# A change to a kernel

A Trainium2 kernel in raw Bass. Each change is traced through the code before it is run; then its result is given, and at the end why.

## The inputs

The reference program's inputs, by name, type and shape:

~~~text
x: float32 [128, 64, 384]
adj: float32 [128, 64, 64]
L0_gnn_Wl: float32 [2, 384, 384]
L0_gnn_bl: float32 [2, 384]
L0_gnn_Ws: float32 [2, 384, 384]
L0_gnn_bs: float32 [2, 384]
L0_gnn_Wr: float32 [2, 384, 384]
L0_gnn_br: float32 [2, 384]
L0_gnn_ln_w: float32 [2, 384]
L0_gnn_ln_b: float32 [2, 384]
L1_gnn_W_left: float32 [384, 384]
L1_gnn_b_left: float32 [384]
L1_gnn_W_self: float32 [384, 384]
L1_gnn_b_self: float32 [384]
L1_gnn_W_right: float32 [384, 384]
L1_gnn_b_right: float32 [384]
L1_gnn_gamma: float32 [384]
L1_gnn_beta: float32 [384]
~~~

## The kernel

This version passes the check below. Parts that the changes do not touch are left out, as marked.

~~~python
import concourse.bass as bass
from concourse import mybir
from contextlib import ExitStack
F32 = mybir.dt.float32
F32R = mybir.dt.float32r
ALU = mybir.AluOpType
ACT = mybir.ActivationFunctionType
AX = mybir.AxisListType
P = 128
NODES = 64
D = 384
CH = D // P
DX = D + 2
TILES = 64
PAIRS = TILES // 2
PHASES = 3
STEPS = PHASES * PAIRS
SCALE = float(D) ** -0.5
LN_EPS = 1e-5
GNN_EPS = 1e-12
GUARD = 1e-10
WARM_UP = 3
HI, LO = 0, 1
LEFT, RIGHT, SELF = 0, 1, 2
ROW_GAMMA, ROW_BETA, ROW_LEFT, ROW_RIGHT, ROW_SELF = range(5)
PIECES = 3 * CH
Q = 32
QUARTERS = P // Q
RUN = 2 * CH * Q
PASSES = ((HI, HI), (HI, LO), (LO, HI))
HALVES = (slice(0, NODES), slice(NODES, P))
class Step:
    def __init__(self, phase, half, parity):
        self.half, self.parity = half, parity
        self.n = 2 * half + parity
        self.phase = self.n // PAIRS if isinstance(half, int) else phase
        self.g = self.n - PAIRS * self.phase
        self.bounded = self.phase != 1
        self.normal = self.n - (PAIRS if self.phase == 2 else 0)
    def before_bounded(self):
        return self.normal if self.bounded else PAIRS
    def ahead(self, k):
        parity = self.parity + k
        return Step(self.phase, self.half + parity // 2, parity % 2)
    def exists(self):
        return not isinstance(self.n, int) or 0 <= self.n < STEPS
    def tile(self, k):
        return 2 * self.n + k
    def slot(self, k):
        return bass.ds(2 * self.g + k, 1)
def at_least(eng, sem, value):
    if not isinstance(value, int) or value > 0:
        eng.wait_ge(sem, value)
PIECES_IN = {1: 2, PAIRS - 4: 1, PAIRS - 3: 2, PAIRS - 2: 2, PAIRS - 1: 2}
def pieces_of(s):
    if not isinstance(s.n, int) or s.phase + 1 == PHASES or s.g not in PIECES_IN:
        return []
    first = sum(count for g, count in PIECES_IN.items() if g < s.g)
    return [(s.phase + 1, first + i) for i in range(PIECES_IN[s.g])]
def walk(eng, body):
    for phase in range(PHASES):
        first, last = phase * PAIRS // 2, (phase + 1) * PAIRS // 2 - 1
        body(Step(phase, first, 0))
        body(Step(phase, first, 1))
        with eng.Fori(first + 1, last - 1) as half:
            body(Step(phase, half, 0))
            body(Step(phase, half, 1))
        for half in (last - 1, last):
            body(Step(phase, half, 0))
            body(Step(phase, half, 1))
def adj_gnn_program(nc, x, adj, weights, vectors, identity, triangles, out):
    x_pairs = x.rearrange("(g k p) d -> g p k d", k=2, p=P)
    out_pairs = out.rearrange("(g k p) d -> g p k d", k=2, p=P)
    squares = nc.dram_tensor("squares", (2, P, QUARTERS, RUN), F32, kind="Internal").ap()
    ctx = ExitStack()
    with ctx:
        def sb(name, shape, dt=F32):
            return ctx.enter_context(nc.sbuf_tensor(name, shape, dt))
        def bank(name):
            return ctx.enter_context(nc.psum_tensor(name, [P, 512], F32))
        def sem(name):
            return ctx.enter_context(nc.semaphore(name))
# ... lines 83 to 85 left out
        vector_rows = sb("vector_rows", [P, 2, 5 * D + 2])
        ident_r = sb("ident_r", [P, P], F32R)
        tri = sb("tri", [P, 5, NODES])
        nodes = sb("nodes", [P, 2 * D])
        turned = sb("turned", [P, QUARTERS, RUN])
        node_t = sb("node_t", [P, 2, 2, CH, 2, P], F32R)
        side_parts = sb("side_parts", [P, 2, 2, DX], F32R)
        score = sb("score", [P, 2, NODES])
        edge = sb("edge", [P, 2, NODES])
        cross = sb("cross", [P, 2, P], F32R)
        own_edge = sb("own_edge", [P, 2, NODES])
        edge_block = sb("edge_block", [P, 2, 2, P])
        attn_t = sb("attn_t", [P, 2, 2, 2, P], F32R)
        adj_in = sb("adj_in", [P, 2, NODES])
        context = sb("context", [P, 2, D])
        row_max = sb("row_max", [P, 2], F32R)
        max_bias = sb("max_bias", [P, 2])
        max_diag = sb("max_diag", [P, 2, NODES], F32R)
        same_graph = sb("same_graph", [P, P], F32R)
        total = sb("total", [P, 2, 2])
# ... lines 106 to 112 left out
        in_stats = sb("in_stats", [P, 2, 6])
        in_moments = sb("in_moments", [P, 2, 2])
        in_spread = sb("in_spread", [P, 2])
        in_rstd = sb("in_rstd", [P, 2])
        in_shift = sb("in_shift", [P, 2])
        scalars = sb("scalars", [P, 8])
        minus_half, ln_eps, gate = scalars[:, 0:2], scalars[:, 2:4], scalars[:, 4:8]
        ident = ident_r[:, :].bitcast(F32)
        first_raw = rows[:, TILES - PIECES:TILES]
        side_bank = [[bank("left_bank0"), bank("left_bank1")], [bank("right_bank0"), bank("right_bank1")]]
        context_bank = [bank("context_bank0"), bank("context_bank1")]
        score_bank = bank("score_bank")
        edge_bank = bank("edge_bank")
        first_bank = [edge_bank, score_bank]
        max_rows = edge_bank[:, 0:2 * NODES].rearrange("p (k i) -> p k i", k=2)
        score_copy = cross[:, :, 0:NODES]
        scores4 = score_bank[:, :].rearrange("p (k a j) -> p k a j", k=2, a=2)
        source = nodes[:, :].rearrange("p (k d) -> p k d", k=2)
        source_blocks = nodes[:, :].rearrange("p (n q y) -> p q n y", q=QUARTERS, y=Q)
        moved = nodes[:, :].rearrange("p (a e) -> p a e", a=QUARTERS)
        moved_rows = nodes[:, :].rearrange("p (a n r) -> p n a r", a=QUARTERS, r=Q)
        identity_in = sem("identity_in")
        triangles_in = sem("triangles_in")
        piece_in = [sem("piece_in0"), sem("piece_in1")]
        bias_rows_in = [sem("bias_rows_in0"), sem("bias_rows_in1")]
        norm_rows_in = [sem("norm_rows_in0"), sem("norm_rows_in1")]
        x_in = [sem("x_in0"), sem("x_in1")]
        residual_in = [sem("residual_in0"), sem("residual_in1")]
        adj_arrived = sem("adj_arrived")
        out_written = [sem("out_written0"), sem("out_written1")]
        consts_set = sem("consts_set")
# ... lines 144 to 151 left out
        in_stats_done = sem("in_stats_done")
        in_stats_raw = sem("in_stats_raw")
        in_spread_done = sem("in_spread_done")
        in_rstd_done = sem("in_rstd_done")
        in_shift_done = sem("in_shift_done")
        source_ready = sem("source_ready")
        nodes_turned = sem("nodes_turned")
        squares_out = sem("squares_out")
        nodes_in = sem("nodes_in")
        first_moved = sem("first_moved")
        first_rounded = sem("first_rounded")
        node_hi = sem("node_hi")
        node_lo = sem("node_lo")
        scored = sem("scored")
        cross_copied = sem("cross_copied")
        cross_turned = sem("cross_turned")
        score_summed = sem("score_summed")
        max_done = sem("max_done")
        max_placed = sem("max_placed")
        max_bias_done = sem("max_bias_done")
        max_spread = sem("max_spread")
        total_done = sem("total_done")
        shift_done = sem("shift_done")
        exp_done = sem("exp_done")
        edge_done = sem("edge_done")
        own_done = sem("own_done")
        diag_done = sem("diag_done")
        den_done = sem("den_done")
        den_sq_done = sem("den_sq_done")
        blocks_placed = sem("blocks_placed")
        attn_hi = sem("attn_hi")
        attn_lo = sem("attn_lo")
# ... lines 184 to 199 left out
        def vector_row(phase, v, extra=0):
            return vector_rows[:, phase % 2, v * D:(v + 1) * D + extra]
        def node_rows(s, part):
            return node_t[:, s.parity, :, :, part].rearrange("p k c (a r) -> p (k c) a r", r=Q)
        def piece_part(phase, i, part):
            return weight[:, phase % 2, i // CH, i % CH, part]
        block = ctx.enter_context(nc.Block())
        @block.sync
        def _(sp):
            def load_x(s):
                at_least(sp, in_stats_done, 2 * s.n - 2)
                sp.dma_start(rows[:, bass.ds(2 * s.g, 2), :],
                             x_pairs[bass.ds(s.g, 1)].rearrange("g p k d -> p (g k) d")).then_inc(x_in[s.parity], 16)
            def load_residual(s):
                at_least(sp, post_done, s.tile(0) - 2)
                sp.dma_start(rows[:, bass.ds(2 * s.g, 2), :],
                             x_pairs[bass.ds(s.g, 1)].rearrange("g p k d -> p (g k) d")).then_inc(residual_in[s.parity], 16)
            def load_adj(s):
                at_least(sp, edge_done, s.n)
                sp.dma_start(adj_in[:, :, :], adj[:, bass.ds(2 * s.g, 2), :]).then_inc(adj_arrived, 16)
            def load_piece(phase, i):
                n = (phase - 1) * PIECES + i
                at_least(sp, piece_lo, n - 1)
                sp.dma_start(piece[:, n % 2], weights[phase, i]).then_inc(piece_in[n % 2], 16)
            def load_bias_rows(phase):
                if phase > 1:
                    for side in (LEFT, RIGHT):
                        sp.wait_ge(side_seeded[side], 2 * PAIRS * (phase - 1))
                    sp.wait_ge(self_seeded, 2 * PAIRS * (phase - 1))
                sp.dma_start(vector_rows[:, phase % 2, ROW_LEFT * D:(ROW_SELF + 1) * D].rearrange("p (v d) -> p v d", d=D),
                             vectors[phase, ROW_LEFT:ROW_SELF + 1].partition_broadcast(P)).then_inc(bias_rows_in[phase % 2], 16)
            def load_norm_rows(phase):
                if phase > 1:
                    sp.wait_ge(post_done, 2 * PAIRS * (phase - 1))
                sp.dma_start(vector_rows[:, phase % 2, ROW_GAMMA * D:(ROW_BETA + 1) * D].rearrange("p (v d) -> p v d", d=D),
                             vectors[phase, ROW_GAMMA:ROW_BETA + 1].partition_broadcast(P)).then_inc(norm_rows_in[phase % 2], 16)
            def store(s):
                at_least(sp, post_done, s.tile(2))
                sp.dma_start(out_pairs[bass.ds(s.g, 1)].rearrange("g p k d -> p (g k) d"), rows[:, bass.ds(2 * s.g, 2), :])\
                  .then_inc(out_written[s.parity], 16)
            def write_squares(s):
                sp.dma_start(squares[s.parity], turned[:, :, :]).then_inc(squares_out, 16)
            def read_squares(s):
                for q in range(QUARTERS):
                    sp.dma_start(moved[q * Q:(q + 1) * Q], squares[s.parity].rearrange("(a y) q e -> q y a e", y=Q)[q])\
                      .then_inc(nodes_in, 16)
            def body(s):
                prev, nxt, after, third, fourth = s.ahead(-1), s.ahead(1), s.ahead(2), s.ahead(3), s.ahead(4)
                first = isinstance(s.n, int) and s.n == 0
                if fourth.exists() and fourth.phase == 0 and not first:
                    load_x(fourth)
                if nxt.exists() and not first:
                    load_adj(nxt)
                for phase, i in pieces_of(s):
                    load_piece(phase, i)
                if s.phase == 1:
                    load_residual(s)
                if isinstance(s.n, int) and s.g == PAIRS - 3 and s.phase + 1 < PHASES:
                    load_bias_rows(s.phase + 1)
                    load_norm_rows(s.phase + 1)
                if third.exists():
                    sp.wait_ge(nodes_turned, third.n - 1)
                elif after.exists():
                    sp.wait_ge(node_lo, after.n)
                    sp.wait_ge(squares_out, 16 * (after.n - 1))
# ... lines 265 to 270 left out
            def load_first(w):
                sp.dma_start(first_raw[:, w * CH:(w + 1) * CH], weights[0, w * CH:(w + 1) * CH].rearrange("c p e -> p c e"))\
                  .then_inc(first_in[w], 16)
            def load_first_bias(w):
                sp.dma_start(vector_row(0, ROW_LEFT + w), vectors[0, ROW_LEFT + w].partition_broadcast(P)).then_inc(first_bias_in[w], 16)
# ... lines 276 to 288 left out
            load_norm_rows(0)
            load_x(Step(0, 2, 0))
            sp.wait_ge(nodes_turned, 1)
            write_squares(Step(0, 1, 0))
            walk(sp, body)
            final = Step(2, STEPS // 2 - 1, 1)
            for k in range(2):
                sp.wait_ge(post_done, final.tile(k) + 1)
                sp.dma_start(out_pairs[final.g, :, k], rows[:, 2 * final.g + k]).then_inc(out_written[final.parity], 16)
            sp.wait_ge(out_written[0], 16 * PAIRS // 2)
            sp.wait_ge(out_written[1], 16 * (PAIRS // 2 + 1))
        @block.tensor
        def _(pe):
            def transpose_first(s):
                at_least(pe, score_summed, 2 * s.n)
                for k in range(2):
                    pe.wait_ge(source_ready, s.tile(k) + 1)
                    for c in range(CH):
                        mm = nc.tensor.transpose(first_bank[k][:, c * P:(c + 1) * P], source[:, k, c * P:(c + 1) * P], ident)
                    mm.then_inc(first_moved, 1)
            def scores(s):
                pe.wait_ge(node_hi, s.n + 1)
                pe.wait_ge(node_lo, s.n + 1)
                at_least(pe, score_summed, 2 * s.n)
                for k in range(2):
                    for c in range(CH):
                        t = node_t[:, s.parity, k, c].rearrange("p a r -> p (a r)")
                        mm = nc.tensor.matmul(score_bank[:, k * 256:(k + 1) * 256], t[:, 0:P], t,
                                              start=(k == 0 and c == 0), stop=(c == CH - 1), skip_group_check=True)
                mm.then_inc(scored, 1)
            def turn_cross(s):
                pe.wait_ge(cross_copied, s.n + 1)
                for k in range(2):
                    mm = nc.tensor.matmul(score_bank[:, k * 256:k * 256 + P], cross[:, k], ident_r[:, :],
                                          start=False, stop=True, skip_group_check=True)
                mm.then_inc(cross_turned, 1)
            def spread_max(s):
                pe.wait_ge(max_placed, s.n + 1 - PAIRS)
                nc.tensor.matmul(edge_bank[:, 0:2 * NODES], same_graph[:, :], max_diag[:, :, :].rearrange("p k i -> p (k i)"),
                                 start=True, stop=True).then_inc(max_spread, 1)
            def project(s, k, w, bank, done, within=None):
                for c in range(CH):
                    if c == CH - 1 and within is not None:
                        within()
                    weights_split(s, k, w, c)
                    for a, b in PASSES:
                        mm = nc.tensor.matmul(bank[:, 0:D], node_t[:, s.parity, k, c, a], weight[:, s.phase % 2, w, c, b],
                                              start=False, stop=(c, a) == (CH - 1, LO), skip_group_check=True)
                        if (c, a) == (CH - 1, LO):
                            mm.then_inc(done, 1)
            def weights_split(s, k, w, c):
                if isinstance(s.n, int) and s.g == 0 and k == 0:
                    if s.phase == 0:
                        pe.wait_ge(first_lo[w], c + 1)
                    else:
                        pe.wait_ge(piece_lo, (s.phase - 1) * PIECES + w * CH + c + 1)
            def project_side(s, k, side, within=None):
                pe.wait_ge(node_hi, s.n + 1)
                pe.wait_ge(node_lo, s.n + 1)
                pe.wait_ge(side_seeded[side], s.tile(k) + 1)
                project(s, k, side, side_bank[side][k], side_product[side], within=within)
            def project_self(s, k, within=None):
                pe.wait_ge(self_seeded, s.tile(k) + 1)
                project(s, k, SELF, context_bank[k], self_product, within=within)
            def weigh(s, k):
                pe.wait_ge(attn_hi, s.n + 1)
                pe.wait_ge(attn_lo, s.n + 1)
                pe.wait_ge(self_scaled, s.tile(k) + 1)
                for side in (RIGHT, LEFT):
                    pe.wait_ge(side_hi[side], s.tile(k) + 1)
                    pe.wait_ge(side_lo[side], s.tile(k) + 1)
                    for a, b in PASSES:
                        mm = nc.tensor.matmul(context_bank[k][:, 0:DX], attn_t[:, a, k, 1 - side], side_parts[:, side, b],
                                              start=False, stop=(side == LEFT and a == LO), skip_group_check=True)
                mm.then_inc(context_product, 1)
            def first_step(s):
                nxt = s.ahead(1)
                project_side(s, 0, RIGHT)
                scores(s)
                project_side(s, 0, LEFT, within=lambda: turn_cross(s))
                project_side(s, 1, RIGHT)
                transpose_first(nxt)
                project_side(s, 1, LEFT)
                project_self(s, 0)
                scores(nxt)
                weigh(s, 0)
                project_self(s, 1, within=lambda: turn_cross(nxt))
            def body(s):
                if isinstance(s.n, int) and s.n == 0:
                    return first_step(s)
                prev, nxt = s.ahead(-1), s.ahead(1)
                project_side(s, 0, RIGHT)
# ... lines 381 to 389 left out
                weigh(s, 0)
                project_side(s, 1, LEFT, within=(lambda: spread_max(nxt)) if nxt.exists() and not nxt.bounded else None)
                project_self(s, 1)
            def open_bank(bank):
                return nc.tensor.matmul(bank[:, :], zeros[:, 0:P], zeros, start=True, stop=True)
            def keep_busy(count):
                for _ in range(count):
                    nc.tensor.matmul(context_bank[1][:, :], zeros[:, 0:P], zeros, start=False, stop=False, skip_group_check=True)
            zeros = attn_t[:, HI].rearrange("p k u r -> p (k u r)")
            pe.wait_ge(zeros_set, 1)
            for k in range(2):
                open_bank(side_bank[RIGHT][k])
                open_bank(side_bank[LEFT][k])
                mm = open_bank(context_bank[k])
            mm.then_inc(banks_open, 1)
            keep_busy(3)
            pe.wait_ge(ident_rounded, 1)
            start = Step(0, 0, 0)
            transpose_first(start)
            keep_busy(6)
            walk(pe, body)
            weigh(Step(2, STEPS // 2 - 1, 1), 1)
        @block.scalar
        def _(act):
            def fill_source(s, k):
                if isinstance(s.n, int) and s.n in (1, 2):
                    act.wait_ge(first_moved, 2 * s.n)
                elif isinstance(s.n, int) and s.n == 3:
                    act.wait_ge(nodes_turned, 1)
                elif not isinstance(s.n, int) or s.n > 3:
                    act.wait_ge(node_lo, s.n - 1)
                if s.phase == 1:
                    nc.scalar.activation(source[:, k:k + 1], rows[:, s.slot(k)], ACT.Relu).then_inc(source_ready, 1)
                else:
                    act.wait_ge(in_shift_done, s.normal + 1)
                    nc.scalar.activation(source[:, k:k + 1], rows[:, s.slot(k)], ACT.Relu, bias=in_shift[:, k:k + 1],
                                         scale=in_rstd[:, k:k + 1]).then_inc(source_ready, 1)
            def split_nodes(s):
                act.wait_ge(nodes_in, 16 * QUARTERS * (s.n - 1))
                nc.scalar.activation(node_rows(s, HI), moved_rows, ACT.Copy).then_inc(node_hi, 1)
            def split_first_nodes(s):
                for k in range(2):
                    act.wait_ge(first_moved, s.tile(k) + 1)
                    nc.scalar.activation(node_t[:, s.parity, k, :, HI], first_bank[k][:, 0:D].rearrange("p (c r) -> p c r", c=CH), ACT.Copy)\
                      .then_inc(first_rounded if k == 0 else node_hi, 1)
            def copy_cross(s):
                act.wait_ge(scored, s.n + 1)
                at_least(act, score_summed, 2 * s.n)
                nc.scalar.activation(cross[:, :, :], scores4[:, :, 1, :], ACT.Copy).then_inc(cross_copied, 1)
            def totals(s):
                act.wait_ge(max_bias_done, s.n + 1 - PAIRS)
                act.wait_ge(den_done, s.tile(0) - 2)
                for k in range(2):
                    nc.scalar.activation(score_copy[:, k], score[:, k], ACT.Exp, bias=max_bias[:, k:k + 1], scale=SCALE,
                                         accum_out=total[:, s.parity, k:k + 1]).then_inc(total_done, 1)
            def exponentials(s):
                if not s.bounded:
                    act.wait_ge(shift_done, s.n + 1 - PAIRS)
                    nc.scalar.activation(score[:, :, :], score[:, :, :], ACT.Exp, scale=SCALE).then_inc(exp_done, 2)
                    return
                act.wait_ge(score_summed, 2 * s.n + 2)
                at_least(act, den_done, s.tile(0) - 2)
                for k in range(2):
                    nc.scalar.activation(score[:, k], score[:, k], ACT.Exp, scale=SCALE,
                                         accum_out=total[:, s.parity, k:k + 1]).then_inc(exp_done, 1)
            def split_edges(s):
                act.wait_ge(blocks_placed, s.n + 1)
                at_least(act, context_product, s.tile(0))
                nc.scalar.activation(attn_t[:, HI].rearrange("p k u r -> p (k u r)"), edge_block[:, :, :, :].rearrange("p k u r -> p (k u r)"),
                                     ACT.Copy).then_inc(attn_hi, 1)
            def bias_row_here(s, k, w):
                if isinstance(s.n, int) and s.g == 0 and k == 0:
                    act.wait_ge(first_bias_in[w] if s.phase == 0 else bias_rows_in[s.phase % 2], 16)
            def seed_side(s, k, side):
                bias_row_here(s, k, side)
                at_least(act, side_lo[side], s.tile(k) - 1)
                nc.scalar.activation(side_bank[side][k][:, 0:D], vector_row(s.phase, ROW_LEFT + side), ACT.Copy)\
                  .then_inc(side_seeded[side], 1)
            def split_side(s, k, side):
                act.wait_ge(side_product[side], s.tile(k) + 1)
                at_least(act, context_product, s.tile(k))
                nc.scalar.activation(side_parts[:, side, HI, 0:D], side_bank[side][k][:, 0:D], ACT.Copy).then_inc(side_hi[side], 1)
            def seed_self(s, k):
                bias_row_here(s, k, SELF)
                at_least(act, centred, s.tile(k) - 1)
                nc.scalar.activation(context_bank[k][:, 0:DX], vector_row(s.phase, ROW_SELF, 2), ACT.Copy)\
                  .then_inc(self_seeded, 1)
            def scale_self(s, k):
                act.wait_ge(self_product, s.tile(k) + 1)
                act.wait_ge(diag_done, s.n + 1)
                nc.scalar.activation(context_bank[k][:, 0:DX], context_bank[k][:, 0:DX], ACT.Identity,
                                     scale=diag[:, s.parity, k:k + 1]).then_inc(self_scaled, 1)
            def split_piece(phase, i):
                n = (phase - 1) * PIECES + i
                act.wait_ge(piece_in[n % 2], 16 * (n // 2 + 1))
                nc.scalar.activation(piece_part(phase, i, HI), piece[:, n % 2], ACT.Copy).then_inc(piece_hi, 1)
            def split_first(w):
                act.wait_ge(first_in[w], 16)
                for i in range(w * CH, (w + 1) * CH):
                    nc.scalar.activation(piece_part(0, i, HI), first_raw[:, i], ACT.Copy).then_inc(first_hi[w], 1)
            def first_step(s):
                nxt, second, third = s.ahead(1), s.ahead(2), s.ahead(3)
# ... lines 492 to 515 left out
            def body(s):
                if isinstance(s.n, int) and s.n == 0:
                    return first_step(s)
                nxt, third = s.ahead(1), s.ahead(3)
                pieces = pieces_of(s)
# ... lines 521 to 540 left out
                seed_self(s, 1)
                if nxt.exists() and nxt.bounded:
                    exponentials(nxt)
                if nxt.exists() and not nxt.bounded:
                    totals(nxt)
                if nxt.exists():
                    seed_side(nxt, 0, RIGHT)
                split_side(s, 1, LEFT)
                if nxt.exists() and not nxt.bounded:
                    exponentials(nxt)
                if len(pieces) > 1:
# ... lines 552 to 554 left out
                scale_self(s, 1)
            act.wait_ge(identity_in, 16)
            nc.scalar.activation(ident_r[:, :], context[:, 0, 0:P], ACT.Copy).then_inc(ident_rounded, 1)
            start = Step(0, 0, 0)
            fill_source(start, 0)
            fill_source(start, 1)
            act.wait_ge(banks_open, 1)
            seed_side(start, 0, RIGHT)
            split_first_nodes(start)
# ... lines 564 to 566 left out
            split_first(LEFT)
            walk(act, body)
        @block.vector
        def _(dve):
            def input_stats(s, k):
                if s.phase == 0:
                    dve.wait_ge(x_in[s.parity], 16 * (s.half + 1))
                at_least(dve, in_rstd_done, s.normal)
                nc.vector.bn_stats(in_stats[:, k], rows[:, s.slot(k)]).then_inc(in_stats_raw, 1)
            def gather_input(s, k):
                dve.wait_ge(in_stats_raw, 2 * s.normal + k + 1)
                nc.vector.memset(gate[:, k:k + 1], 0.0)
                nc.vector.bn_aggr(in_moments[:, k], in_stats[:, k]).then_inc(in_stats_done, 1)
            def input_shift(s):
                dve.wait_ge(in_rstd_done, s.normal + 1)
                at_least(dve, source_ready, s.tile(0))
                nc.vector.scalar_tensor_tensor(in_shift[:, :], in_moments[:, :, 0], -1.0, in_rstd[:, :],
                                               ALU.mult, ALU.mult).then_inc(in_shift_done, 1)
            def turn_nodes(s):
                dve.wait_ge(source_ready, s.tile(2))
                at_least(dve, squares_out, 16 * (s.n - 2))
                nc.vector.transpose(turned[:, :, :], source_blocks).then_inc(nodes_turned, 1)
            def split_nodes(s):
                dve.wait_ge(node_hi, s.n + 1)
                nc.vector.tensor_tensor(node_rows(s, LO), moved_rows, node_rows(s, HI).bitcast(F32), ALU.subtract).then_inc(node_lo, 1)
            def split_first_nodes(s):
                for k in range(2):
                    if k == 0:
                        dve.wait_ge(first_rounded, s.n + 1)
                    else:
                        dve.wait_ge(node_hi, s.n + 1)
                    mm = nc.vector.tensor_tensor(node_t[:, s.parity, k, :, LO],
                                                 first_bank[k][:, 0:D].rearrange("p (c r) -> p c r", c=CH),
                                                 node_t[:, s.parity, k, :, HI].bitcast(F32), ALU.subtract)
                mm.then_inc(node_lo, 1)
            def sum_scores(s):
                dve.wait_ge(cross_turned, s.n + 1)
                for h, half in enumerate(HALVES):
                    nc.vector.tensor_tensor(score[half], scores4[half, :, 0, h * NODES:(h + 1) * NODES],
                                            cross[half, :, h * NODES:(h + 1) * NODES].bitcast(F32),
                                            ALU.add).then_inc(score_summed, 1)
            def row_maximum(s):
                dve.wait_ge(score_summed, 2 * s.n + 2)
                nc.vector.tensor_reduce(row_max[:, :], score[:, :, :], op=ALU.max, axis=AX.X).then_inc(max_done, 1)
            def place_max(s):
                dve.wait_ge(max_done, s.n + 1 - PAIRS)
                nc.vector.tensor_tensor(max_diag[:, :, :], tri[:, 4:5, :].to_broadcast([P, 2, NODES]),
                                        row_max[:, :].bitcast(F32).unsqueeze(2).to_broadcast([P, 2, NODES]), ALU.mult).then_inc(max_placed, 1)
                nc.vector.scalar_tensor_tensor(max_bias[:, :], row_max[:, :].bitcast(F32), 2 * SCALE, minus_half[:, :],
                                               ALU.mult, ALU.mult).then_inc(max_bias_done, 1)
            def shift_scores(s):
                dve.wait_ge(max_spread, s.n + 1 - PAIRS)
                dve.wait_ge(total_done, 2 * (s.n + 1 - PAIRS))
                nc.vector.tensor_tensor(score[:, :, :], score[:, :, :], max_rows, ALU.subtract).then_inc(shift_done, 1)
            def mask_edges(s):
                dve.wait_ge(exp_done, 2 * s.n + 2)
                dve.wait_ge(adj_arrived, 16 * (s.n + 1))
                at_least(dve, blocks_placed, s.n)
                at_least(dve, own_done, s.n)
                nc.vector.tensor_tensor(edge[:, :, :], score[:, :, :], adj_in[:, :, :], ALU.mult).then_inc(edge_done, 1)
            def denominator(s, k):
                dve.wait_ge(context_product, s.tile(k) + 1)
                dve.wait_ge(exp_done, 2 * s.n + 2)
                at_least(dve, den_sq_done, s.n)
                nc.vector.scalar_tensor_tensor(den[:, k:k + 1], total[:, s.parity, k:k + 1], GUARD, context_bank[k][:, D:D + 1],
                                               ALU.mult, ALU.add).then_inc(den_done, 1)
            def diagonal(s):
                dve.wait_ge(own_done, s.n + 1)
                nc.vector.tensor_reduce(diag[:, s.parity], own_edge[:, :, :], op=ALU.add, axis=AX.X).then_inc(diag_done, 1)
            def squared_denominator(s):
                dve.wait_ge(den_done, s.tile(2))
                at_least(dve, spread_done, s.n)
                nc.vector.tensor_tensor(den_sq[:, :], den[:, :], den[:, :], ALU.mult).then_inc(den_sq_done, 1)
            def split_first(w):
                for i in range(CH):
                    dve.wait_ge(first_hi[w], i + 1)
                    nc.vector.tensor_tensor(piece_part(0, w * CH + i, LO), first_raw[:, w * CH + i],
                                            piece_part(0, w * CH + i, HI).bitcast(F32), ALU.subtract).then_inc(first_lo[w], 1)
            def split_edges(s):
                dve.wait_ge(attn_hi, s.n + 1)
                nc.vector.tensor_tensor(attn_t[:, LO].rearrange("p k u r -> p (k u r)"),
                                        edge_block[:, :, :, :].rearrange("p k u r -> p (k u r)"),
                                        attn_t[:, HI].rearrange("p k u r -> p (k u r)").bitcast(F32),
                                        ALU.subtract).then_inc(attn_lo, 1)
            def split_side(s, k, side):
                dve.wait_ge(side_hi[side], s.tile(k) + 1)
                nc.vector.tensor_tensor(side_parts[:, side, LO, 0:D], side_bank[side][k][:, 0:D],
                                        side_parts[:, side, HI, 0:D].bitcast(F32), ALU.subtract).then_inc(side_lo[side], 1)
            def context_stats(s, k):
                dve.wait_ge(context_product, s.tile(k) + 1)
                nc.vector.bn_stats(stats[:, k], context_bank[k][:, 0:D]).then_inc(stats_done, 1)
            def gather_moments(s, k):
                dve.wait_ge(stats_done, s.tile(k) + 1)
                nc.vector.memset(gate[:, 2 + k:3 + k], 0.0)
                nc.vector.bn_aggr(moments[:, k], stats[:, k]).then_inc(moments_done, 1)
            def spreads(s):
                dve.wait_ge(moments_done, s.tile(2))
                dve.wait_ge(den_sq_done, s.n + 1)
                nc.vector.scalar_tensor_tensor(spread[:, :], den_sq[:, :], GNN_EPS, moments[:, :, 1],
                                               ALU.mult, ALU.add).then_inc(spread_done, 1)
            def centre(s, k):
                if isinstance(s.n, int) and s.g == 0:
                    dve.wait_ge(norm_rows_in[s.phase % 2], 16 * (s.phase // 2 + 1))
                dve.wait_ge(moments_done, s.tile(k) + 1)
                at_least(dve, post_done, s.tile(k) - 1)
                nc.vector.scalar_tensor_tensor(context[:, k], context_bank[k][:, 0:D], moments[:, k, 0:1],
                                               vector_row(s.phase, ROW_GAMMA),
                                               ALU.subtract, ALU.mult).then_inc(centred, 1)
            def norm(s, k):
                dve.wait_ge(rstd_done, s.n + 1)
                dve.wait_ge(centred, s.tile(k) + 1)
                to, done = (rows[:, s.slot(k)], post_done) if s.phase == 0 else (context[:, k:k + 1], normed)
                nc.vector.scalar_tensor_tensor(to, context[:, k:k + 1], rstd[:, k:k + 1],
                                               vector_row(s.phase, ROW_BETA).unsqueeze(1),
                                               ALU.mult, ALU.add).then_inc(done, 1)
            def residual(s, k):
                dve.wait_ge(normed, s.tile(k) + 1 - 2 * PAIRS)
                if s.phase == 1:
                    dve.wait_ge(residual_in[s.parity], 16 * (s.half + 1 - PAIRS // 2))
                nc.vector.scalar_tensor_tensor(rows[:, s.slot(k)], context[:, k:k + 1], 0.0, rows[:, s.slot(k)], ALU.max, ALU.add).then_inc(post_done, 1)
            def gather_stats(s):
                input_stats(s, 0)
                input_stats(s, 1)
                gather_input(s, 0)
                gather_input(s, 1)
            def first_step(s):
                nxt, second, third, fourth = s.ahead(1), s.ahead(2), s.ahead(3), s.ahead(4)
                split_side(s, 0, RIGHT)
                sum_scores(s)
                split_side(s, 0, LEFT)
                mask_edges(s)
                gather_stats(second)
                split_first(SELF)
                split_first_nodes(nxt)
                input_shift(second)
                diagonal(s)
                split_edges(s)
                gather_stats(third)
                turn_nodes(second)
                input_shift(third)
                split_side(s, 1, RIGHT)
                split_side(s, 1, LEFT)
                sum_scores(nxt)
                context_stats(s, 0)
                denominator(s, 0)
                turn_nodes(third)
                gather_moments(s, 0)
                mask_edges(nxt)
                centre(s, 0)
                gather_stats(fourth)
                input_shift(fourth)
            def body(s):
                if isinstance(s.n, int) and s.n == 0:
                    return first_step(s)
                prev, nxt, third, fourth = s.ahead(-1), s.ahead(1), s.ahead(3), s.ahead(4)
                diagonal(s)
                if nxt.exists():
                    split_nodes(nxt)
                if prev.exists():
                    context_stats(prev, 1)
                    denominator(prev, 1)
                split_side(s, 0, RIGHT)
                if prev.exists():
                    gather_moments(prev, 1)
                    squared_denominator(prev)
                    spreads(prev)
                if third.exists():
                    turn_nodes(third)
                split_side(s, 0, LEFT)
                split_edges(s)
                if prev.exists():
                    centre(prev, 1)
                if fourth.exists() and fourth.bounded:
                    input_stats(fourth, 0)
                    input_stats(fourth, 1)
                if prev.exists():
                    norm(prev, 0)
                if nxt.exists():
                    sum_scores(nxt)
                if nxt.exists() and not nxt.bounded:
                    row_maximum(nxt)
                    place_max(nxt)
                if fourth.exists() and fourth.bounded:
                    gather_input(fourth, 0)
                    gather_input(fourth, 1)
                if prev.exists() and prev.phase > 0:
                    residual(prev, 0)
                split_side(s, 1, RIGHT)
                if prev.exists():
                    norm(prev, 1)
                context_stats(s, 0)
                denominator(s, 0)
                if nxt.exists() and nxt.bounded:
                    mask_edges(nxt)
                gather_moments(s, 0)
                if fourth.exists() and fourth.bounded:
                    input_shift(fourth)
                if nxt.exists() and not nxt.bounded:
                    shift_scores(nxt)
                if prev.exists() and prev.phase > 0:
                    residual(prev, 1)
                centre(s, 0)
                if nxt.exists() and not nxt.bounded:
                    mask_edges(nxt)
                split_side(s, 1, LEFT)
            start = Step(0, 0, 0)
            nc.vector.memset(attn_t[:, HI].bitcast(F32), 0.0).then_inc(zeros_set, 1)
            for h, half in enumerate(HALVES):
                nc.vector.memset(same_graph[half, half].bitcast(F32), 1.0)
                nc.vector.memset(same_graph[half, HALVES[1 - h]].bitcast(F32), 0.0)
            nc.vector.memset(side_parts[:, :, HI, D:D + 1].bitcast(F32), 1.0)
            nc.vector.memset(side_parts[:, :, LO, D:D + 1].bitcast(F32), 0.0)
# ... lines 779 to 802 left out
        def _(pool):
            def input_rstd(s):
                pool.wait_ge(in_stats_done, 2 * s.normal + 2)
                at_least(pool, source_ready, s.tile(0))
                nc.gpsimd.tensor_tensor(in_spread[:, :], in_moments[:, :, 1], ln_eps[:, :], ALU.add).then_inc(in_spread_done, 1)
                pool.wait_ge(in_spread_done, s.normal + 1)
                nc.gpsimd.tensor_tensor(in_rstd[:, :], in_spread[:, :], minus_half[:, :], ALU.pow).then_inc(in_rstd_done, 1)
            def output_rstd(s):
                pool.wait_ge(spread_done, s.n + 1)
                nc.gpsimd.tensor_tensor(rstd[:, :], spread[:, :], minus_half[:, :], ALU.pow).then_inc(rstd_done, 1)
            def place_edges(s):
                pool.wait_ge(edge_done, s.n + 1)
                at_least(pool, diag_done, s.n)
                nc.gpsimd.tensor_tensor(own_edge[:, :, :], edge[:, :, :], tri[:, 4:5, :].to_broadcast([P, 2, NODES]), ALU.mult)\
                  .then_inc(own_done, 1)
                at_least(pool, attn_lo, s.n)
                nc.gpsimd.tensor_tensor(edge_block[:, :, :, :].rearrange("p k u (h j) -> p k (u h) j", h=2),
                                        edge[:, :, :].unsqueeze(2).to_broadcast([P, 2, 4, NODES]),
                                        tri[:, 0:4, :].unsqueeze(1).to_broadcast([P, 2, 4, NODES]), ALU.mult).then_inc(blocks_placed, 1)
            def split_piece(phase, i):
                n = (phase - 1) * PIECES + i
                pool.wait_ge(piece_hi, n + 1)
                nc.gpsimd.tensor_tensor(piece_part(phase, i, LO), piece[:, n % 2], piece_part(phase, i, HI).bitcast(F32),
                                        ALU.subtract).then_inc(piece_lo, 1)
            def first_step(s):
                place_edges(s)
                input_rstd(s.ahead(2))
                input_rstd(s.ahead(3))
                place_edges(s.ahead(1))
                input_rstd(s.ahead(4))
            def body(s):
                if isinstance(s.n, int) and s.n == 0:
                    return first_step(s)
                prev, nxt, fourth = s.ahead(-1), s.ahead(1), s.ahead(4)
                pieces = pieces_of(s)
                if prev.exists():
                    output_rstd(prev)
                if fourth.exists() and fourth.bounded:
                    input_rstd(fourth)
                if len(pieces) > 0:
                    split_piece(*pieces[0])
                if len(pieces) > 1:
                    split_piece(*pieces[1])
                if nxt.exists():
                    place_edges(nxt)
            pool.wait_ge(consts_set, 1)
            start = Step(0, 0, 0)
            input_rstd(start)
            input_rstd(start.ahead(1))
            pool.wait_ge(triangles_in, 16)
            walk(pool, body)
            output_rstd(Step(2, STEPS // 2 - 1, 1))
def kernel(**inputs):
# ... lines 856 to 859 left out
    def layer(kind, name):
        return [given["L0_gnn_" + kind[0]][0], given["L0_gnn_" + kind[0]][1], given["L1_gnn_" + kind[1]]][name]
# ... lines 862 to 878 left out
    aps = [nc.dram_tensor(name, a.shape, mybir.dt.from_np(a.dtype), kind="ExternalInput").ap() for name, a in arrays.items()]
    out = nc.dram_tensor("out", (TILES * P, D), F32, kind="ExternalOutput").ap()
# ... lines 881 to 884 left out
~~~

## The check

Each version is built for the chip and then run in the instruction-level simulator with its race detector on. The run must end, and the outputs must be finite and agree with the reference within bounds. A version can fail by a data race, a semaphore race, a deadlock, NaN or inf, wrong values, a read of memory that it has not written, or a refusal by the build. The simulator fills memory that was never written with NaN and refuses most reads of bytes that still belong to an earlier tile.

## Change 1, to the kernel above

~~~diff
--- before.py
+++ after.py
@@ -125,6 +125,10 @@
         edge_bank = bank("edge_bank")
         first_bank = [edge_bank, score_bank]
         max_rows = edge_bank[:, 0:2 * NODES].rearrange("p (k i) -> p k i", k=2)
+        cross_blocks = cross[:, :, :].rearrange("p a (b j) -> p (a b) j", b=2)
+        cross_pack = cross_blocks[:, 1:3].rearrange("p b j -> p (b j)")
+        cross_here = [cross_blocks[half, 1 - h:4 - h:2] for h, half in enumerate(HALVES)]
+        turned_cross = edge_bank[:, 3 * P:4 * P].rearrange("p (k j) -> p k j", k=2)
         score_copy = cross[:, :, 0:NODES]
         scores4 = score_bank[:, :].rearrange("p (k a j) -> p k a j", k=2, a=2)
         source = nodes[:, :].rearrange("p (k d) -> p k d", k=2)
@@ -164,7 +168,9 @@
         node_lo = sem("node_lo")
         scored = sem("scored")
         cross_copied = sem("cross_copied")
+        cross_packed = sem("cross_packed")
         cross_turned = sem("cross_turned")
+        cross_added = sem("cross_added")
         score_summed = sem("score_summed")
         max_done = sem("max_done")
         max_placed = sem("max_placed")
@@ -317,11 +323,17 @@
                                               start=(k == 0 and c == 0), stop=(c == CH - 1), skip_group_check=True)
                 mm.then_inc(scored, 1)
             def turn_cross(s):
-                pe.wait_ge(cross_copied, s.n + 1)
-                for k in range(2):
-                    mm = nc.tensor.matmul(score_bank[:, k * 256:k * 256 + P], cross[:, k], ident_r[:, :],
-                                          start=False, stop=True, skip_group_check=True)
-                mm.then_inc(cross_turned, 1)
+                if not s.bounded:
+                    pe.wait_ge(cross_copied, s.n + 1 - PAIRS)
+                    for k in range(2):
+                        mm = nc.tensor.matmul(score_bank[:, k * 256:k * 256 + P], cross[:, k], ident_r[:, :],
+                                              start=False, stop=True, skip_group_check=True)
+                    mm.then_inc(cross_turned, 1)
+                    return
+                pe.wait_ge(cross_packed, 4 * (s.normal + 1))
+                at_least(pe, cross_added, s.normal)
+                nc.tensor.matmul(edge_bank[:, 3 * P:4 * P], cross_pack, ident_r[:, :],
+                                 start=True, stop=True, skip_group_check=True).then_inc(cross_turned, 1)
             def spread_max(s):
                 pe.wait_ge(max_placed, s.n + 1 - PAIRS)
                 nc.tensor.matmul(edge_bank[:, 0:2 * NODES], same_graph[:, :], max_diag[:, :, :].rearrange("p k i -> p (k i)"),
@@ -434,8 +446,16 @@
                       .then_inc(first_rounded if k == 0 else node_hi, 1)
             def copy_cross(s):
                 act.wait_ge(scored, s.n + 1)
+                if not s.bounded:
+                    at_least(act, score_summed, 2 * s.n)
+                    nc.scalar.activation(cross[:, :, :], scores4[:, :, 1, :], ACT.Copy).then_inc(cross_copied, 1)
+                    return
+                at_least(act, cross_turned, s.n)
                 at_least(act, score_summed, 2 * s.n)
-                nc.scalar.activation(cross[:, :, :], scores4[:, :, 1, :], ACT.Copy).then_inc(cross_copied, 1)
+                for h, half in enumerate(HALVES):
+                    nc.scalar.activation(cross_here[h], scores4[half, :, 1, half], ACT.Copy).then_inc(cross_packed, 1)
+                for h, half in enumerate(HALVES):
+                    nc.scalar.activation(cross_blocks[HALVES[1 - h], 1 + h], scores4[half, 1 - h, 1, half], ACT.Copy).then_inc(cross_packed, 1)
             def totals(s):
                 act.wait_ge(max_bias_done, s.n + 1 - PAIRS)
                 act.wait_ge(den_done, s.tile(0) - 2)
@@ -447,7 +467,7 @@
                     act.wait_ge(shift_done, s.n + 1 - PAIRS)
                     nc.scalar.activation(score[:, :, :], score[:, :, :], ACT.Exp, scale=SCALE).then_inc(exp_done, 2)
                     return
-                act.wait_ge(score_summed, 2 * s.n + 2)
+                act.wait_ge(cross_added, s.normal + 1)
                 at_least(act, den_done, s.tile(0) - 2)
                 for k in range(2):
                     nc.scalar.activation(score[:, k], score[:, k], ACT.Exp, scale=SCALE,
@@ -600,11 +620,21 @@
                                                  node_t[:, s.parity, k, :, HI].bitcast(F32), ALU.subtract)
                 mm.then_inc(node_lo, 1)
             def sum_scores(s):
+                if not s.bounded:
+                    dve.wait_ge(cross_turned, s.n + 1)
+                    for h, half in enumerate(HALVES):
+                        nc.vector.tensor_tensor(score[half], scores4[half, :, 0, h * NODES:(h + 1) * NODES],
+                                                cross[half, :, h * NODES:(h + 1) * NODES].bitcast(F32),
+                                                ALU.add).then_inc(score_summed, 1)
+                    return
+                dve.wait_ge(cross_packed, 4 * (s.normal + 1))
+                for h, half in enumerate(HALVES):
+                    nc.vector.tensor_tensor(score[half], scores4[half, :, 0, half], cross_here[h].bitcast(F32),
+                                            ALU.add).then_inc(score_summed, 1)
+            def add_cross(s):
                 dve.wait_ge(cross_turned, s.n + 1)
-                for h, half in enumerate(HALVES):
-                    nc.vector.tensor_tensor(score[half], scores4[half, :, 0, h * NODES:(h + 1) * NODES],
-                                            cross[half, :, h * NODES:(h + 1) * NODES].bitcast(F32),
-                                            ALU.add).then_inc(score_summed, 1)
+                dve.wait_ge(score_summed, 2 * s.n + 2)
+                nc.vector.tensor_tensor(score[:, :, :], score[:, :, :], turned_cross, ALU.add).then_inc(cross_added, 1)
             def row_maximum(s):
                 dve.wait_ge(score_summed, 2 * s.n + 2)
                 nc.vector.tensor_reduce(row_max[:, :], score[:, :, :], op=ALU.max, axis=AX.X).then_inc(max_done, 1)
@@ -693,6 +723,7 @@
                 nxt, second, third, fourth = s.ahead(1), s.ahead(2), s.ahead(3), s.ahead(4)
                 split_side(s, 0, RIGHT)
                 sum_scores(s)
+                add_cross(s)
                 split_side(s, 0, LEFT)
                 mask_edges(s)
                 gather_stats(second)
@@ -707,6 +738,7 @@
                 split_side(s, 1, RIGHT)
                 split_side(s, 1, LEFT)
                 sum_scores(nxt)
+                add_cross(nxt)
                 context_stats(s, 0)
                 denominator(s, 0)
                 turn_nodes(third)
@@ -736,12 +768,16 @@
                 split_edges(s)
                 if prev.exists():
                     centre(prev, 1)
+                if nxt.exists() and nxt.bounded:
+                    sum_scores(nxt)
                 if fourth.exists() and fourth.bounded:
                     input_stats(fourth, 0)
                     input_stats(fourth, 1)
                 if prev.exists():
                     norm(prev, 0)
-                if nxt.exists():
+                if nxt.exists() and nxt.bounded:
+                    add_cross(nxt)
+                elif nxt.exists():
                     sum_scores(nxt)
                 if nxt.exists() and not nxt.bounded:
                     row_maximum(nxt)
~~~

### Trace

1. Hunks in order.
- Views: `cross_blocks` cuts `cross` into four 64-column blocks; `cross_pack` is blocks 1 and 2; `cross_here` is blocks 1,3 on rows 0-63 and 0,2 on rows 64-127; `turned_cross` is `edge_bank` columns 384-511.
- Semaphores `cross_packed` and `cross_added` are new.
- `turn_cross`: bounded steps write `edge_bank`; phase 1 keeps `score_bank`, with the count rebased by PAIRS.
- `copy_cross`: four small ACT copies for bounded steps.
- `exponentials`: waits `cross_added`.
- `sum_scores` is split, and `add_cross` is new on DVE.
- DVE `first_step` and `body`: in `first_step`, `add_cross` directly follows each `sum_scores`; in `body`, `sum_scores(nxt)` is issued earlier when `nxt` is bounded, with `add_cross(nxt)` at the old place.

2. Are the blocks right? For h=0, `1 - h:4 - h:2` is 1:4:2, blocks 1 and 3; for h=1 it is 0:3:2, blocks 0 and 2. Each destination is [64,2,64], and so is `scores4[half, :, 1, half]`. Block 1 rows 0-63 hold tile k=0, graph 0. The second loop with h=0 writes rows 64-127 of block 1 from `scores4[0:64, 1, 1, 0:64]`, which is k=1, graph 0. With h=1, block 2 rows 0-63 get k=0, graph 1, while its rows 64-127 hold k=1, graph 1 from the first loop. All 128 x 128 values of `cross_pack` are written.

3. Does the transpose put them where `turned_cross` expects? `cross_pack.T @ ident` gives partition i, column r = pack[r, i]. Partitions 0-63 get k=0 graph 0 transposed in columns 0-63 and k=1 graph 0 in 64-127. Partitions 64-127 get graph 1 of k=0, then of k=1. With "p (k j)" this matches `score[half, k]`. The sum is hh + hl + hl transposed, as before. Values agree.

4. Are the operands legal? ACT reads PSUM and writes SBUF at start partitions 0 and 64, with fp32-size elements. `add_cross` has one PSUM input and one SBUF input, within the limit of one PSUM tensor input. The matmul output is 128 fp32 columns inside one bank, and both operands are F32R as in the old form.

5. Counts. `cross_packed` rises by 4 per bounded step: n=0 needs 4, n=31 needs 128, n=64 has `normal` 32 and needs 132. `cross_added` rises once per bounded step: `exponentials` of n=64 needs 33, which that step supplies. `cross_copied` starts in phase 1: n=32 needs 1, n=63 needs 32. `cross_turned` rises in every step, so the waits for n+1 hold throughout. Inside a Fori, `nxt` stays in the phase, since the first two and last four steps are peeled.

6. Is `cross` overwritten early? Bounded `copy_cross(n)` waits `cross_turned` n and `score_summed` 2n, so PE and DVE have both finished reading. Unbounded `copy_cross(32)` lacks the `cross_turned` wait, and `sum_scores(31)` no longer implies it. But it waits `scored` 33. `turn_cross(31)` belongs to step 30's body and `scores(32)` to step 31's, judging by the pattern in `first_step`; the exact places in `body` are left out. Matmuls complete in program order according to the Trainium skill's TensorE page, so `scored` covers the read. For n=64, `score_summed` 128 follows `cross_turned` 64. `score_copy` shares `cross` and is written by ACT before; the `scored` that `copy_cross` waits for follows a `node_hi` that ACT raises after that write.

7. `score_bank`: `scores(n+1)` waits `score_summed` 2n+2. Those sums wait for all four copies, so ACT and DVE have both left the bank. The later transposed add no longer touches it.

8. `score`: `sum_scores(nxt)` now comes earlier in DVE order. Its former reader `mask_edges(s)` is in the previous body, ahead of the DVE instruction that raises `node_lo` for `scores(nxt)`, and `sum_scores(nxt)` waits for `cross_packed`, which follows `scores(nxt)`; `exponentials(s)` was finished before that through `exp_done`. `add_cross` waits `score_summed` 2n+2 for its own engine's result, and `exponentials` waits `cross_added`. Closed.

9. `edge_bank` in steady state: `turn_cross(n+1)` waits `cross_added` equal to `normal`, so the preceding read is over. At n=32, `spread_max` waits `max_placed` 1; `place_max(32)` follows `add_cross(31)` on DVE, a strict FIFO. At n=64, `turn_cross` follows `cross_packed` 132, hence `scored` 65, hence `node_lo` 65. That increment comes from DVE's body 63, after `shift_scores(63)` in body 62. Closed.

10. `edge_bank` at the start: `turn_cross(0)` follows `scores(0)`, which waits `node_lo` 1, so the first reads of columns 0-383 are done. Then `transpose_first(1)` writes columns 0-383. Can it meet `add_cross(0)` reading columns 384-511 of the same bank? It waits `score_summed` 2, which is signalled before `add_cross(0)`, plus `source_ready` 3. Columns are disjoint, so no bytes are lost, but the PSUM page asks for guarding by bank and quadrant. The link could come from ACT: `exponentials(0)` waits `cross_added` 1, and a later `fill_source(1)` on ACT would carry that order. ACT's `first_step` and part of its preamble are left out, so this stays open. In time, the last LEFT chunk and all nine matmuls of `project_side(s, 1, RIGHT)` stand between `turn_cross(0)` and the transpose, while DVE issues `add_cross(0)` directly after its sums.

11. Is there a cycle? In DVE `first_step`, `add_cross(0)` needs `turn_cross(0)`, which sits before the last LEFT chunk and needs the copies and the weight pieces, not `split_side(s, 0, LEFT)`. `add_cross(nxt)` needs `turn_cross(nxt)`, at the same PE place that the old `sum_scores(nxt)` already waited on. In `body`, the earlier `sum_scores(nxt)` needs ACT's `copy_cross(nxt)`. What moved behind it are `input_stats(fourth)` and `norm(prev, 0)`. `source_ready` of third uses an `in_shift_done` from the previous body, and `seed_self(s, 1)` needs `centre(prev, 1)`, still ahead. Pool's `output_rstd(prev)` needs `spreads(prev)`, also ahead. No printed wait leads back, though ACT lines 521 to 540 and PE lines 381 to 389 are left out.

12. Weighing: arithmetic, counts and reuse close. The riskiest new access is the `edge_bank` read of `add_cross`; in steady state `at_least(pe, cross_added, s.normal)` closes it. The one residue is the bank sharing with `transpose_first(1)`, on disjoint columns and far apart in time, possibly ordered by unseen ACT lines. The forecast is a pass, with a bank conflict as the chief alternative.

Verdict before the run: it passes the check (chance of passing: 68 in 100).

### Result

The version failed with a data race.

~~~text
PsumBankConflict: PSUM bank conflict (core 0): PE WRITE(edge_bank) and the earlier DVE READ(edge_bank) both use PSUM bank 7, partitions 0-31, and nothing orders them: the earlier instruction is DVE instruction #38 and engine PE is only synchronized with DVE instructions through #37.
Prior Instruction I-4935 : DVE TensorTensor wait:S[score_summed]>=2 out=[dt.float32@score_set:[[128, 128], [1, 128]]] in=[dt.float32@score_set:[[128, 128], [1, 128]], dt.float32@edge_bank_set+384:[[512, 128], [1, 128]]] op=AluOpType.add  update:S[cross_added]++1
Current Instruction I-626 :  PE Matmult wait:S[source_ready]>=3 out=[dt.float32@edge_bank_set:[[512, 128], [1, 128]]] in=[dt.float32@ident_r_set:[[128, 128], [1, 128]], dt.float32@nodes_set:[[768, 128], [1, 128]]] start_tensor_calc=True stop_tensor_calc=True is_transpose=True tile_size=(128, 128) tile_position=(0, 0) 
~~~

## Trying a fix

Step 10 found it: DVE #38 is `add_cross(0)` reading `edge_bank+384`; the PE write is `transpose_first(1)`, whose `score_summed` 2 orders it only after #37. The repair must make that transpose wait for `cross_added` 1; here the wait covers its first bank write.

~~~diff
--- before.py
+++ after.py
@@ -308,4 +308,5 @@
             def transpose_first(s):
                 at_least(pe, score_summed, 2 * s.n)
+                at_least(pe, cross_added, s.n)
                 for k in range(2):
                     pe.wait_ge(source_ready, s.tile(k) + 1)
~~~

The start call has n = 0 and adds no wait; the call for n = 1 waits for `cross_added` 1, which `add_cross(0)` signals after reading bank 7. Its producer needs `turn_cross(0)`, issued earlier on PE, so no printed cycle appears. Later PE writes to `edge_bank` are already ordered. The main risk is a second fault hidden behind this one, perhaps at the phase changes around left-out lines; a pass is more likely. Chance of passing: 87 in 100.

The patched version passed the check.

The run confirms that the added order removes the reported conflict and that the check finds no other fault; the patched version was not run on a chip. The patch cures the fault. It gives up the overlap of `add_cross(0)` with `transpose_first(1)`, in which the two could meet in one bank; the writes of k = 1 to `score_bank` and the PE work queued behind them wait as well. The older `score_summed` wait could be dropped, since `add_cross(0)` itself waits for that count; no run tested this.

## Why change 1 failed

The deciding rule is the one on the Trainium skill's PSUM page: TensorE and VectorE must be kept apart per bank and quadrant, whatever the columns. Before the change no cross sum read `edge_bank`. Its start-up reads were covered by the `node_hi` and `node_lo` waits of `scores(0)` and `scores(1)`, and `score_summed` released `score_bank`.

By the same page a chip does not arbitrate: an overlap raises `PSUM_COLLISION`, and a colliding read mostly gets wrong data. The failing version is therefore exposed. Twelve matmuls stand between `turn_cross(0)` and the transpose, so an actual overlap is unlikely but not excluded.

The trace in hindsight. Step 10 found the exact pair and the too-early `score_summed`, yet left it open and let time decide: "Columns are disjoint, so no bytes are lost", and in step 12 "far apart in time". The first does not follow, since a colliding read can return wrong data in disjoint columns too, and neither is an order. Step 10 also hoped that `fill_source(1)` might carry `cross_added`, with no printed line for it. ACT's queue would carry it only if `exponentials(0)` stood before `fill_source(1)`. The message shows that no such order holds: the transpose waits for `source_ready` 3, and PE is still synchronized with DVE only through #37.

Step 12 then ranked this unclosed pair below a pass, calling it a "residue". Step 9 closed only the steady state, where `transpose_first` does not appear among the printed lines. Step 7 holds for `score_bank`. The patched version supplies the missing link on PE itself.

To carry over. When a change puts a new read into a PSUM bank, list every access that another engine makes to the same quadrants of that bank, start-up paths included, and find what orders each one before or after this read, be it a direct wait or a chain of waits and queue order. Disjoint columns and distance in the instruction stream do not count as order.
